# A two-layer graph network forward pass with neighbour lists

A Trainium2 kernel in Tile, and a series of changes to it. Each change is traced through the code, then its result is given.

The kernel handles 4096 nodes as 32 blocks of 128, in four quarters of eight. It loads the adjacency into mask tiles, packs it into words on the tensor engine, and takes 24 candidates for each row of a block with vector `max` and `match_replace`; these become neighbour lists, with a tail for longer rows. Sixteen units of two blocks gather neighbour rows, weigh them and sum them into a per-quarter tile `y`; the same unit or a later one adds each block's tail, `middle` turns finished groups into second-layer operands, and `acc` collects the output. The calls are gathered in `plan` with an estimated time, sorted by it, and issued with a priority; dependencies recorded in call order supply the semaphores, and pools with one to three buffers pace tile reuse.

## The inputs

The reference program's inputs, by name, type and shape:

~~~text
x: float32 [4096, 64]
adj: float32 [4096, 4096]
L0_gnn_weight: float32 [64, 64]
L0_gnn_bias: float32 [64]
L1_gnn_weight: float32 [64, 64]
L1_gnn_bias: float32 [64]
~~~

## The kernel

This version passes the check below. Parts that the changes do not touch are left out, as marked.

~~~python
import math
from contextlib import ExitStack
import numpy as np
import concourse.bass as bass
import concourse.tile as tile
from concourse import mybir
from concourse.masks import make_identity, make_lower_triangular
from concourse._compat import with_exitstack
F32 = mybir.dt.float32
BF16 = mybir.dt.bfloat16
F8 = mybir.dt.float8e4
AF = mybir.ActivationFunctionType
ALU = mybir.AluOpType
AX = mybir.AxisListType
PSUM = bass.MemoryType.PSUM
P = 128
LN_EPS = 1e-5
MIN_NORM = 1e-15
DEG_MIN = 1e-8
MAX_NEIGH = 100.0
CLIP2 = 2.0 * math.atanh(float(np.float32(1.0 - 1e-5)))
HALF_CLIP2 = float(np.float32(CLIP2 / 2.0))
CLIP2 = 2.0 * HALF_CLIP2
U_MIN = 2e-4
U_SLOPE = 2.0 * (2.0 / 3.0 - 8.0 / 15.0 * U_MIN)
Y_MIN = 2.0 ** -24
B_MIN = 1e-7
LN_SHIFT = 34
LN2 = math.log(2.0)
BIG = 128.0
W_SHIFT = 26
# ... lines 32 to 34 left out
QB = 8
GRP = 16
CAND = 24
ELL = 8
EXTRA = 8
TAILW = CAND - ELL + EXTRA
SUB = 40
REST = 64
TB = 2
MAXT = 3
ROW1 = 4096.0
NH = 2
W8_SHIFT = 14
ONE = 14
LD = 3
DIG = 5
CNT0 = 288
MAX_DEG = 30
TANH_LOW = 0.09
TANH_C = [-1 / 3, 2 / 15, -17 / 315, 62 / 2835, -1382 / 155925, 21844 / 6081075]
TANH_TOP = 20.0
# ... lines 56 to 66 left out
):
    nc = tc.nc
    N, D = x.shape
    NB = N // P
    SB = 4
    SW = SB * P
    NS = NB // SB
    DA = D + 2
    x_v = x.rearrange("(b p) c -> p b c", p=P)
    out_v = out.rearrange("(b p) c -> p b c", p=P)
    const = ctx.enter_context(tc.tile_pool(name="const", bufs=1))
    maskp = ctx.enter_context(tc.tile_pool(name="mask", bufs=1))
    vp = ctx.enter_context(tc.tile_pool(name="vp", bufs=1, space=bass.MemoryType.DRAM))
    nc.scalar.preload_act_table_set("natural_log_exp_and_others")
    ident = const.tile([P, P], F32, name="ident")
    make_identity(nc, ident)
    ones = const.tile([P, P], F32, name="ones")
    nc.vector.memset(ones, 1.0)
    shp_c = const.tile([P, 1], F32, name="shp_c")
    nc.vector.memset(shp_c, 0.5 * LN_SHIFT * LN2)
    shm_c = const.tile([P, 1], F32, name="shm_c")
    nc.vector.memset(shm_c, -0.5 * LN_SHIFT * LN2)
    low_c = const.tile([P, 1], F32, name="low_c")
    nc.vector.memset(low_c, U_SLOPE * U_MIN)
    one_deg = const.tile([P, D + 3], BF16, name="one_deg")
    nc.vector.memset(one_deg, 0.0)
    nc.vector.memset(one_deg[:, D + 2 : D + 3], 1.0)
    ident_b = const.tile([P, P], BF16, name="ident_b")
    nc.vector.tensor_copy(ident_b, ident)
    w0_sb = const.tile([D, D], F32, name="w0_sb")
    nc.scalar.dma_start(out=w0_sb, in_=w0)
    w1_sb = const.tile([D, D], F32, name="w1_sb")
    nc.scalar.dma_start(out=w1_sb, in_=w1)
    b0_sb = const.tile([P, D], F32, name="b0_sb")
    nc.scalar.dma_start(out=b0_sb, in_=b0.partition_broadcast(P))
    b1_sb = const.tile([P, D], F32, name="b1_sb")
    nc.scalar.dma_start(out=b1_sb, in_=b1.partition_broadcast(P))
    def cols(t, n=D):
        return t.unsqueeze(2).to_broadcast([t.shape[0], t.shape[1], n])
    def layernorm_relu(pool, xin, h, sq):
        mean = pool.tile([P, NB], F32, name="ln_mean")
        ve = pool.tile([P, NB], F32, name="ln_ve")
        r = pool.tile([P, NB], F32, name="ln_r")
        t = pool.tile([P, NB], F32, name="ln_t")
        nc.vector.tensor_reduce(mean, xin, AX.X, ALU.add)
        nc.vector.tensor_scalar(mean, mean, 1.0 / D, None, ALU.mult)
        nc.vector.tensor_tensor(h, xin, cols(mean), ALU.subtract)
        nc.scalar.activation(sq, h, AF.Square)
        nc.vector.tensor_reduce(ve, sq, AX.X, ALU.add)
        nc.vector.tensor_scalar(ve, ve, 1.0 / D, LN_EPS, ALU.mult, ALU.add)
        nc.scalar.activation(r, ve, AF.Ln)
        nc.scalar.activation(r, r, AF.Exp, scale=-0.5)
        nc.vector.tensor_tensor(t, r, r, ALU.mult)
        nc.vector.tensor_tensor(t, t, ve, ALU.mult)
        nc.vector.tensor_scalar(t, t, -0.5, 1.5, ALU.mult, ALU.add)
        nc.vector.tensor_tensor(r, r, t, ALU.mult)
        nc.vector.scalar_tensor_tensor(h, h, 0.0, cols(r), ALU.max, ALU.mult)
    masks = [maskp.tile([P, NB, SW], F8, name=f"mask{s}") for s in range(NS)]
    v_dram = vp.tile([N, D], F32, name="v_dram")
    with ExitStack() as l0:
        keep = l0.enter_context(tc.tile_pool(name="keep", bufs=1))
        hb = keep.tile([P, NB, DA + 1], F32, name="hb")
        lhs = keep.tile([DA, N], F32, name="lhs")
        bv = keep.tile([P, NB], F32, name="bv")
        ab = keep.tile([P, NB], F32, name="ab")
        rb = keep.tile([P, NB], F32, name="rb")
        sg = keep.tile([P, NB], F32, name="sg")
        nsg = keep.tile([P, NB], F32, name="nsg")
        kap = keep.tile([P, NB], F32, name="kap")
        with tc.tile_pool(name="prep", bufs=1) as prep, tc.tile_pool(
            name="prep_ps", bufs=2, space=PSUM
        ) as pps:
            xin = prep.tile([P, NB, D], F32, name="xin")
            nc.sync.dma_start(out=xin, in_=x_v)
            h = prep.tile([P, NB, D], F32, name="h")
            sq = prep.tile([P, NB, D], F32, name="sq")
            x2 = prep.tile([P, NB], F32, name="x2")
# ... lines 144 to 155 left out
            nc.vector.tensor_tensor(hb[:, :, 0:D], h, cols(rb), ALU.mult)
            nc.vector.tensor_tensor(hb[:, :, D : D + 1], x2.unsqueeze(2), rb.unsqueeze(2), ALU.mult)
            nc.vector.tensor_copy(hb[:, :, D + 1 : D + 2], rb.unsqueeze(2))
            nc.vector.memset(hb[:, :, DA : DA + 1], 0.0)
            for g in range(NS):
                tp = pps.tile([P, SW], F32, name="tp")
                for k in range(SB):
                    nc.tensor.transpose(tp[0:DA, bass.ts(k, P)], hb[:, g * SB + k, 0:DA], ident)
                nc.scalar.copy(lhs[:, bass.ts(g, SW)], tp[0:DA, :])
        adjp = l0.enter_context(tc.tile_pool(name="adjp", bufs=4))
        work = l0.enter_context(tc.tile_pool(name="work", bufs=4))
        work3 = l0.enter_context(tc.tile_pool(name="work3", bufs=3))
        work2 = l0.enter_context(tc.tile_pool(name="work2", bufs=2))
        side = l0.enter_context(tc.tile_pool(name="side", bufs=2))
        fin = l0.enter_context(tc.tile_pool(name="fin", bufs=1))
        ps_u = l0.enter_context(tc.tile_pool(name="ps_u", bufs=2, space=PSUM))
        ps_a = l0.enter_context(tc.tile_pool(name="ps_a", bufs=2, space=PSUM))
        ps_g = l0.enter_context(tc.tile_pool(name="ps_g", bufs=2, space=PSUM))
        ps_m = l0.enter_context(tc.tile_pool(name="ps_m", bufs=2, space=PSUM))
        def group(s):
            hb2 = fin.tile([P, SB, DA], F32, name="hb2")
# ... lines 177 to 180 left out
            tp = ps_m.tile([P, SW], F32, name="mi")
            for k in range(SB):
                nc.tensor.transpose(tp[0:DA, bass.ts(k, P)], hb2[:, k, :], ident)
            rhs = side.tile([DA, SW], F32, name="rhs")
            nc.scalar.copy(rhs, tp[0:DA, :])
            sp = ps_m.tile([P, SW], F32, name="mi")
            for k in range(SB):
                dg = fin.tile([P, P], F32, name="dg")
# ... lines 189 to 191 left out
            sgb = side.tile([P, SW], BF16, name="sgb")
            nc.scalar.copy(sgb, sp)
            return {
                "rhs": rhs,
                "sgb": sgb,
                "g": ps_g.tile([P, SW], F32, name="g"),
            }
        def load(s, j):
            a_sb = adjp.tile([P, SB, P], F32, name="a_sb")
            nc.sync.dma_start(
                out=a_sb,
                in_=adj[bass.ts(s, SW), bass.ts(j, P)].rearrange("(b p) f -> p b f", p=P),
            )
            return a_sb
        def distance(t):
            j, gr = t["j"], t["gr"]
            u_ps = ps_u.tile([P, SW], F32, name="u_ps")
# ... lines 209 to 211 left out
            t["u"] = u = work.tile([P, SW], F32, name="u")
            t["q"] = q = work3.tile([P, SW], F32, name="q")
            t["d"] = d = work3.tile([P, SW], F32, name="d")
            t["r"] = r = work.tile([P, SW], F32, name="r")
# ... lines 216 to 222 left out
        def sum_roots(t):
            nc.gpsimd.tensor_tensor(t["u"], t["u"], t["q"], ALU.add)
        def arcsinh(t):
            nc.scalar.activation(t["u"], t["u"], AF.Ln, bias=1.0, scale=2.0)
        def clip(t):
            j, u, q = t["j"], t["u"], t["q"]
            nc.vector.tensor_scalar(
                q, t["gr"]["sgb"], nsg[:, j : j + 1], HALF_CLIP2, ALU.mult, ALU.add
            )
            nc.vector.scalar_tensor_tensor(u, u, CLIP2, q, ALU.min, ALU.max)
        def weigh_edges(t):
            nc.gpsimd.tensor_tensor(t["r"], t["u"], t["r"], ALU.mult)
            nc.gpsimd.tensor_tensor(t["r"], t["r"], t["d"], ALU.add)
        def transpose(t):
            a_ps = ps_a.tile([P, SW], BF16, name="a_ps")
            upper = t["a"].bitcast(BF16)
            for k in range(SB):
                nc.tensor.transpose(a_ps[:, bass.ts(k, P)], upper[:, k, 1 : 2 * P : 2], ident_b)
            nc.scalar.activation(masks[t["s"]][:, t["j"], :], a_ps, AF.Copy, saturate=False)
        def aggregate(t):
            s, j, r = t["s"], t["j"], t["r"]
            at = masks[s][:, j, :]
            g = t["gr"]["g"][0 : DA + 1, :]
            nc.tensor.matmul(g, lhsT=one_deg, rhs=at, start=(j == 0), stop=False)
            nc.vector.tensor_tensor(r, at, r, ALU.mult)
            nc.tensor.matmul(g, lhsT=hb[:, j, :], rhs=r, start=False, stop=(j == NB - 1))
        def finish(s, gr):
            bs = bass.ts(s, SB)
            gs = fin.tile([DA + 1, SW], F32, name="gs")
            nc.scalar.copy(gs, gr["g"][0 : DA + 1, :])
            gp = ps_m.tile([P, SW], F32, name="mi")
            gpv = gp[:, 0 : SB * (DA + 1)].rearrange("p (k c) -> p k c", k=SB)
            for k in range(SB):
                nc.tensor.transpose(gpv[:, k, :], gs[:, bass.ts(k, P)], ident[0 : DA + 1, 0 : DA + 1])
            gc = fin.tile([P, SB, DA + 1], F32, name="gc")
            nc.vector.tensor_copy(gc, gpv)
            kd = fin.tile([P, SB], F32, name="kd")
            av = fin.tile([P, SB], F32, name="av")
            dt = fin.tile([P, SB], F32, name="dt")
            tmp = fin.tile([P, SB, D], F32, name="tmp")
            nc.vector.tensor_scalar(
                dt.unsqueeze(2), gc[:, :, DA : DA + 1], DEG_MIN, None, ALU.max
            )
            nc.vector.reciprocal(kd, dt)
# ... lines 267 to 270 left out
            nc.vector.tensor_tensor(
                av.unsqueeze(2), gc[:, :, D : D + 1], gc[:, :, D + 1 : D + 2], ALU.add
            )
            nc.vector.scalar_tensor_tensor(av, dt, -2.0, av, ALU.mult, ALU.add)
# ... lines 275 to 280 left out
            tp = ps_m.tile([P, SW], F32, name="mi")
            for k in range(SB):
                nc.tensor.transpose(tp[0:D, bass.ts(k, P)], tmp[:, k, :], ident)
            at = fin.tile([DA + 1, SW], F32, name="gs")
            nc.scalar.copy(at[0:D, :], tp[0:D, :])
            tr = ps_m.tile([P, SW], F32, name="mi")
            for k in range(SB):
# ... lines 288 to 294 left out
            nc.vector.tensor_tensor(
                tmp,
                tr[:, 0 : SB * D].rearrange("p (k c) -> p k c", k=SB),
                b0_sb.unsqueeze(1).to_broadcast([P, SB, D]),
                ALU.add,
            )
# ... lines 301 to 326 left out
    l1 = ctx.enter_context(tc.tile_pool(name="l1", bufs=1))
    x1 = l1.tile([P, NB, D], F32, name="x1")
    sup = l1.tile([P, NB, 2 * D], BF16, name="sup")
    sup3 = l1.tile([P, NB, D], BF16, name="sup3")
    tri_f = l1.tile([P, P], F32, name="tri_f")
    make_lower_triangular(nc, tri_f, val=1.0, diag=False)
    nc.vector.scalar_tensor_tensor(tri_f, ident, -BIG, tri_f, ALU.mult, ALU.add)
    before = l1.tile([P, P], BF16, name="before")
    nc.vector.tensor_copy(before, tri_f)
    rest = l1.tile([P, P], BF16, name="rest")
    nc.vector.tensor_scalar(rest, tri_f, -1.0, 1.0, ALU.mult, ALU.add)
    w_c = l1.tile([P, 1], F32, name="w_c")
    nc.vector.memset(w_c, -(BIG + W_SHIFT) * LN2)
    pair = l1.tile([P, D], F32, name="pair")
    nc.vector.tensor_tensor(pair, ident[:, 0:D], ident[:, D : 2 * D], ALU.add)
    rows = l1.tile([P, NB], mybir.dt.int32, name="rows")
    nc.gpsimd.iota(rows, pattern=[[P, NB]], base=0, channel_multiplier=1)
    with tc.tile_pool(name="mid", bufs=1) as mid, tc.tile_pool(name="mid2", bufs=2) as mid2, tc.tile_pool(
        name="mid_ps", bufs=2, space=PSUM
    ) as mps:
        nc.sync.dma_start(out=x1, in_=x_v)
        h = mid.tile([P, NB, D], F32, name="h1")
        sq = mid.tile([P, NB, D], F32, name="sq1")
        vn = mid.tile([P, NB], F32, name="vn")
        th = mid.tile([P, NB], F32, name="th")
        v_all = mid.tile([P, NB, D], F32, name="v_all")
# ... lines 353 to 369 left out
        for g in range(NS):
            bs = bass.ts(g, SB)
            tp = mps.tile([P, SW], F32, name="tp1")
            for k in range(SB):
                nc.tensor.transpose(tp[0:D, bass.ts(k, P)], h[:, g * SB + k, :], ident)
            ht = mid2.tile([D, SW], F32, name="ht")
            nc.scalar.copy(ht, tp[0:D, :])
            sp = mps.tile([P, SB, D], F32, name="sp1")
            for k in range(SB):
# ... lines 379 to 381 left out
            res = mid2.tile([P, SB, D], F32, name="res")
            nc.vector.tensor_copy(res, sp)
            parts = [sup[:, bs, 0:D], sup[:, bs, D : 2 * D], sup3[:, bs, :]]
            for n, part in enumerate(parts):
                nc.vector.tensor_copy(part, res)
                if n < 2:
                    nc.vector.tensor_tensor(res, res, part, ALU.subtract)
        nc.vector.tensor_tensor(x1, x1, b1_sb.unsqueeze(1).to_broadcast([P, NB, D]), ALU.add)
    wk = ctx.enter_context(tc.tile_pool(name="wk", bufs=8))
    fk = ctx.enter_context(tc.tile_pool(name="fk", bufs=2))
    def write(s, o_ps, pool):
        bs = bass.ts(s, SB)
        ot = fk.tile([P, SW], F32, name="ot")
        nc.scalar.mul(ot, o_ps, 2.0**W_SHIFT)
        rp = pool.tile([P, SW], F32, name=f"t{s % 4}")
# ... lines 397 to 401 left out
        o_sb = fk.tile([P, SB, D], F32, name="o_sb")
        nc.vector.tensor_tensor(o_sb, rpv, x1[:, bs, :], ALU.add)
        nc.sync.dma_start(out=out_v[:, bs, :], in_=o_sb)
    for half in range(2):
        with tc.tile_pool(name=f"ps_t{half}", bufs=1, space=PSUM) as ps_t, tc.tile_pool(
            name=f"ps_o{half}", bufs=1, space=PSUM
        ) as ps_o:
            groups = range(half * 4, half * 4 + 4)
            t_ps = {s: ps_t.tile([P, SW], F32, name=f"t{s % 4}") for s in groups}
            o_ps = {s: ps_o.tile([P, SW], F32, name=f"o{s % 4}") for s in groups}
            def gather(j, ws):
                for s, w in ws.items():
                    nc.tensor.matmul(
# ... lines 415 to 425 left out
            with tc.manual_schedule():
                prev = None
                for j in reversed(range(NB)):
# ... lines 429 to 437 left out
                    if prev is not None:
                        gather(*prev)
                    ws = {}
                    for s in groups:
                        ws[s] = wk.tile([P, SW], BF16, name="w")
# ... lines 443 to 453 left out
                    prev = (j, ws)
                gather(*prev)
            for s in groups:
                write(s, o_ps[s], ps_t)
# ... lines 458 to 468 left out
):
    nc = tc.nc
    N, D = x.shape
    NB = N // P
    NQ = NB // QB
    QR = QB * P
    DT = D + 1
    JH = NB // NH
    HC = N // NH
    NG = N // GRP
    GB = P // GRP
    NSL = 2 * ELL + MAXT * TB
    SB = 4
    SW = SB * P
# ... lines 483 to 485 left out
    def nodes(v, b, n):
        h, j = divmod(b, JH)
        return v[:, h, j : j + n, :]
    dram = ctx.enter_context(tc.tile_pool(name="dram", bufs=1, space=bass.MemoryType.DRAM))
    tab_d = dram.tile([N, DT], F32, name="tab_d")
    hp_d = dram.tile([P, NB, 3 * DT], BF16, name="hp_d")
    tl_d = [dram.tile([QB, P, TAILW], F32, name=f"tl_d{q}") for q in range(NQ)]
    ta_d = [dram.tile([P, SUB], F32, name=f"ta_d{q}") for q in range(NQ)]
    flag_d = dram.tile([1, 1], I32, name="flag_d")
    tab_v = tab_d.rearrange("(p b) c -> p b c", b=NB)
    with ExitStack() as fast:
        fast.enter_context(tc.block(name="lists", schedule_with_timeline_sim=True))
        const = fast.enter_context(tc.tile_pool(name="const", bufs=1))
        maskp = fast.enter_context(tc.tile_pool(name="mask", bufs=1))
        nc.scalar.preload_act_table_set("natural_log_exp_and_others")
        ident = const.tile([P, P], F32, name="ident")
        make_identity(nc, ident)
        ident_b = const.tile([P, P], BF16, name="ident_b")
        nc.vector.tensor_copy(ident_b, ident)
        shp_c = const.tile([P, 1], F32, name="shp_c")
        nc.vector.memset(shp_c, 0.5 * LN_SHIFT * LN2)
        shm_c = const.tile([P, 1], F32, name="shm_c")
        nc.vector.memset(shm_c, -0.5 * LN_SHIFT * LN2)
        w_c = const.tile([P, 1], F32, name="w_c")
        nc.vector.memset(w_c, (W8_SHIFT + 1) * LN2)
        b0_sb = const.tile([P, D], F32, name="b0_sb")
        nc.scalar.dma_start(out=b0_sb, in_=b0.partition_broadcast(P))
        b1_sb = const.tile([P, D], F32, name="b1_sb")
        nc.scalar.dma_start(out=b1_sb, in_=b1.partition_broadcast(P))
        w0_sb = const.tile([D, D], F32, name="w0_sb")
        nc.scalar.dma_start(out=w0_sb, in_=w0)
        w1_sb = const.tile([D, D], F32, name="w1_sb")
        nc.scalar.dma_start(out=w1_sb, in_=w1)
        w1n_sb = const.tile([D, D], F32, name="w1n_sb")
        nc.vector.tensor_scalar(w1n_sb, w1_sb, -1.0, None, ALU.mult)
        tri = const.tile([P, P], BF16, name="tri")
        ones_b = const.tile([P, P], BF16, name="ones_b")
        nc.vector.memset(ones_b, 1.0)
        last = const.tile([P, P], F8W, name="last")
        part_i = const.tile([P, 1], I32, name="part_i")
        nc.gpsimd.iota(part_i, pattern=[[0, 1]], base=0, channel_multiplier=1)
        grp_i = const.tile([P, 1], I32, name="grp_i")
        nc.vector.tensor_scalar(grp_i, part_i, GB - 1, None, ALU.bitwise_and)
        grp = const.tile([P, 1], F32, name="grp")
        nc.vector.tensor_copy(grp, grp_i)
        col8_i = const.tile([P, GB], I32, name="col8_i")
        nc.gpsimd.iota(col8_i, pattern=[[1, GB]], base=0, channel_multiplier=0)
        gm = const.tile([P, GB], F32, name="gm")
        nc.vector.tensor_scalar(gm, col8_i, grp, None, ALU.is_equal)
        pw_i = const.tile([P, 1], I32, name="pw_i")
# ... lines 536 to 538 left out
        pk = const.tile([P, 2, 32], BF16, name="pk")
        nc.vector.memset(pk, 0.0)
        nc.vector.tensor_scalar(pk[:, 0, 0:GB], gm, pw_i.bitcast(F32), None, ALU.mult)
        gn = const.tile([1, CNT0 + NH * 32], BF16, name="gn")
        ones_r = const.tile([1, P], BF16, name="ones_r")
        nc.vector.memset(ones_r, 1.0)
        ones_c = const.tile([P, 1], F32, name="ones_c")
        nc.vector.memset(ones_c, 1.0)
        row_b = const.tile([P, 1], F32, name="row_b")
        nc.vector.tensor_copy(row_b, part_i)
        nc.vector.tensor_scalar(row_b, row_b, ROW1, ROW1 - NG, ALU.mult, ALU.add)
        row128 = const.tile([P, P], BF16, name="row128")
        full = const.tile([P, NQ, 6], F32, name="full")
        nc.vector.memset(full, 0.0)
        bv = const.tile([P, NB], F32, name="bv")
        kap = const.tile([P, NB], F32, name="kap")
        srb = const.tile([P, NB], F32, name="srb")
        deg = const.tile([P, NB], F32, name="deg")
        ell_v = const.tile([P, NB, ELL], F32, name="ell_v")
        ell_i = const.tile([P, NB, ELL], I32, name="ell_i")
        tail_i = const.tile([P, NB, TB], I32, name="tail_i")
        tail_r = const.tile([P, NB, TB], F32, name="tail_r")
        acc = const.tile([P, NB, D], F32, name="acc")
        nc.scalar.copy(acc, b1_sb.unsqueeze(1).to_broadcast([P, NB, D]))
        def cols(t, n=D):
            return t.unsqueeze(2).to_broadcast([t.shape[0], t.shape[1], n])
        def layernorm_relu(pool, xin, h, sq):
            nb = xin.shape[1]
            mean = pool.tile([P, nb], F32, name="ln_mean")
            ve = pool.tile([P, nb], F32, name="ln_ve")
            r = pool.tile([P, nb], F32, name="ln_r")
            t = pool.tile([P, nb], F32, name="ln_t")
            nc.vector.tensor_reduce(mean, xin, AX.X, ALU.add)
            nc.vector.tensor_scalar(mean, mean, 1.0 / D, None, ALU.mult)
            nc.vector.tensor_tensor(h, xin, cols(mean), ALU.subtract)
            nc.scalar.activation(sq, h, AF.Square)
            nc.vector.tensor_reduce(ve, sq, AX.X, ALU.add)
            nc.vector.tensor_scalar(ve, ve, 1.0 / D, LN_EPS, ALU.mult, ALU.add)
            nc.scalar.activation(r, ve, AF.Ln)
            nc.scalar.activation(r, r, AF.Exp, scale=-0.5)
            nc.vector.tensor_tensor(t, r, r, ALU.mult)
            nc.vector.tensor_tensor(t, t, ve, ALU.mult)
            nc.vector.tensor_scalar(t, t, -0.5, 1.5, ALU.mult, ALU.add)
            nc.vector.tensor_tensor(r, r, t, ALU.mult)
            nc.vector.scalar_tensor_tensor(h, h, 0.0, cols(r), ALU.max, ALU.mult)
        def tanh_over(pool, s):
            rn, n, th, p = (pool.tile(list(s.shape), F32, name=f"th_{k}") for k in "rntp")
# ... lines 586 to 608 left out
        masks = [maskp.tile([P, NB, QR], F8W, name=f"mask{q}") for q in range(NQ)]
        adjp = fast.enter_context(tc.tile_pool(name="adjp", bufs=1))
        room = adjp.tile([P, LD * HC], F32, name="room")
        lst = fast.enter_context(tc.tile_pool(name="lst", bufs=1))
        prep = fast.enter_context(tc.tile_pool(name="prep", bufs=1))
        late2 = masks[NQ - 2].bitcast(F32).rearrange("p b c -> p (b c)")[:, 16 * QR // 4 :]
        gn_i = late2[0:1, 0:NG].bitcast(I32)
        nc.gpsimd.iota(
# ... lines 617 to 643 left out
        nc.vector.tensor_scalar(
            last,
            ident[:, P - 1 : P].to_broadcast([P, P]),
            2.0 ** (W8_SHIFT + 1),
            None,
            ALU.mult,
            saturate=False,
        )
        late = masks[NQ - 1].bitcast(F32).rearrange("p b c -> p (b c)")
        def part(at, n):
            return late[:, at : at + NB * n].rearrange("p (b c) -> p b c", c=n)
# ... lines 655 to 658 left out
        x2 = prep.tile([P, NB], F32, name="x2")
        ab = prep.tile([P, NB], F32, name="ab")
        sg = prep.tile([P, NB], F32, name="sg")
# ... lines 662 to 673 left out
        nc.gpsimd.dma_start(out=tab_v, in_=tab)
        hp = masks[NQ - 2].bitcast(BF16).rearrange("p b c -> p (b c)")[:, 0 : NB * 3 * DT]
        hp = hp.rearrange("p (b n c) -> p b n c", n=3, c=DT)
        for n in range(3):
# ... lines 678 to 681 left out
        gp = fast.enter_context(tc.tile_pool(name="gp", bufs=2))
        blk = fast.enter_context(tc.tile_pool(name="blk", bufs=1))
        blk2 = fast.enter_context(tc.tile_pool(name="blk2", bufs=2))
        yp = fast.enter_context(tc.tile_pool(name="yp", bufs=3))
        mid = fast.enter_context(tc.tile_pool(name="mid", bufs=1))
        ps_a = fast.enter_context(tc.tile_pool(name="ps_a", bufs=2, space=PSUM))
        ps_w = fast.enter_context(tc.tile_pool(name="ps_w", bufs=2, space=PSUM))
        ps_t = fast.enter_context(tc.tile_pool(name="ps_t", bufs=1, space=PSUM))
        ps_o = fast.enter_context(tc.tile_pool(name="ps_o", bufs=1, space=PSUM))
        ps_s = fast.enter_context(tc.tile_pool(name="ps_s", bufs=1, space=PSUM))
        ps_m = fast.enter_context(tc.tile_pool(name="ps_m", bufs=1, space=PSUM))
        EARLY = {"middle":30,"search":30,"fetch_words":30,"tail_rows":30,"differ":30,"weigh":30,"total":30,"total_tail":30,"ell_lists":30,"tail_split":20,"tail_first":20,"tail_second":20,"gather":30,"fetch":30}
        st = {}
        groups = [(0, 8), (8, 8), (16, 8), (24, 6), (30, 2)]
        sums = [(0, 16, (0, 1)), (16, 7, (2,)), (23, 6, (3,)), (29, 3, (4,))]
        def bf(at, n):
            return room[:, at : at + n // 2].bitcast(BF16)
        W3 = 3 * D
        sup, o = [], 0
        for c, (_, nb, _) in enumerate(sums):
            n = nb + (c == len(sums) - 1)
            sup.append(bf(o, n * W3).rearrange("p (b c) -> p b c", c=W3))
# ... lines 704 to 714 left out
        def load(rb, h, n):
# ... lines 716 to 723 left out
            a_ps = ps_a.tile([P, QB, P], BF16, name="a_ps")
# ... lines 725 to 737 left out
        def pack(rb, h, n):
            q, b = divmod(rb, QB)
            if h == 0 and n == 0:
                st["words", rb] = ps_w.tile([P, SW], F32, name="words")
# ... lines 742 to 762 left out
        def fetch_words(rb):
            st["wsb", rb] = lst.tile([P, NG], F32, name="wsb")
            nc.scalar.copy(st["wsb", rb], st["words", rb][:, 0:NG])
            if rb % 2 == 0:
                st["cn", rb // 2] = lst.tile([P, 2, NH * 32], F32, name="cn")
            nc.scalar.copy(
                st["cn", rb // 2][:, rb % 2, :], st["words", rb][:, CNT0 : CNT0 + 32 * NH]
            )
        def counts(rb):
            cn = st["cn", rb // 2].bitcast(I32).rearrange("p r (h f) -> p (r h) f", h=NH)
            dg = lst.tile([P, 2 * NH, P // 32, 32], I32, name="dg")
# ... lines 774 to 777 left out
            db = st["db", rb // 2] = lst.tile([P, 2 * NH, P], BF16, name="db")
# ... lines 779 to 785 left out
        def seeds(rb):
            q, b = divmod(rb, QB)
            db = st["db", rb // 2]
            rp = ps_t.tile([P, NH, 2, P], BF16, name="t")
# ... lines 790 to 792 left out
            rt = lst.tile([P, NH, 2 * P], BF16, name="rt")
            nc.scalar.copy(rt, rp.rearrange("p h r i -> p h (r i)"))
            t = ps_t.tile([P, NH, 2 * P], F32, name="t")
            nc.tensor.matmul(t[:, 0, :], lhsT=tri, rhs=rt[:, 0, :], start=True, stop=False)
# ... lines 797 to 803 left out
        def search(rb):
            q, b = divmod(rb, QB)
            if b == 0:
                st["cand", q] = lst.tile([P, QB, CAND], F32, name="cand")
            src = st["wsb", rb]
            for r in range(CAND // 8):
                top = st["cand", q][:, b, r * 8 : r * 8 + 8]
                nc.vector.max(out=top, in_=src)
                if r < CAND // 8 - 1:
                    nc.vector.match_replace(
                        out=src, in_to_replace=top, in_values=src, imm_value=0.0
                    )
        def ell_lists(rb, nb):
# ... lines 817 to 819 left out
            ci = lst.tile([P, 4, ELL], I32, name="ci4")[:, 0:nb]
            e = lst.tile([P, 4, ELL], I32, name="e4")[:, 0:nb]
            kk = lst.tile([P, 4, ELL], F32, name="kk4")[:, 0:nb]
            t = lst.tile([P, 4, ELL], F32, name="t4")[:, 0:nb]
# ... lines 824 to 830 left out
        def tail_split(q):
# ... lines 832 to 836 left out
            NC = QB * CAND
            scr = blk.tile([P, NSL, DT], F32, name="d").rearrange("p s c -> p (s c)")
# ... lines 839 to 862 left out
            ex = lst.tile([P, QB, EXTRA], F32, name="ex")
# ... lines 864 to 868 left out
            tl = lst.tile([P, QB, TAILW], F32, name="tl")
            NL = CAND - ELL
# ... lines 871 to 877 left out
        def tail_first(q):
            ti = lst.tile([P, 8 * TAILW], F32, name="tl")
# ... lines 880 to 882 left out
            ta = lst.tile([P, SUB], F32, name="ta")
# ... lines 884 to 891 left out
            tac = lst.tile([P, 4, SUB // 4], F32, name="tac")
            nc.vector.tensor_copy(tac, ta.rearrange("p (m k) -> p k m", k=4))
            nc.sync.dma_start(out=ta_d[q], in_=tac.rearrange("p k m -> p (k m)"))
        def tail_second(q):
            M = SUB // 4
            GW = P // 8
            tb_i = lst.tile([4 * QB, GW * M], F32, name="tb_i")
# ... lines 899 to 904 left out
            tb = lst.tile([4 * QB, REST], F32, name="tb")
# ... lines 906 to 913 left out
            lt = lst.tile([32, REST], F32, name="lt")
            nc.vector.transpose(lt, tb)
            lv = lt.rearrange("p (s t n b) -> p s n b t", s=2, t=TB, n=2)
            li = lst.tile([P, QB, TB], I32, name="li")
# ... lines 918 to 925 left out
        def fetch(u):
            rb = u["ell"]
            hi = blk2.tile([P, 2, DT], F32, name="hi")
            u["hi"] = hi[:, :, 1:DT]
            nc.scalar.dma_start(out=hi, in_=tab_v[:, rb : rb + 2, :])
            if u["tail"]:
                t0, nt = u["tail"]
                u["mr"] = blk.tile([P, MAXT * TB, P], F32, name="mr")
# ... lines 934 to 938 left out
        def gather(u):
            rb = u["ell"]
            g = u["g"] = gp.tile([P, NSL, DT], F32, name="g")
# ... lines 942 to 953 left out
        def tail_rows(u):
# ... lines 955 to 958 left out
            oh = u["oh"] = blk.tile([P, MAXT * TB, P], BF16, name="oh")
# ... lines 960 to 968 left out
            mp = ps_m.tile([P, MAXT * TB, P], BF16, name="mi")
            for k in range(nb):
                nc.tensor.transpose(mp[:, k, :], oh[:, k, :], ident_b)
            mt = u["mt"]
            nc.scalar.copy(mt[:, 0:nb], mp[:, 0:nb])
            sel = u["sel"] = ps_s.tile([P, MAXT * TB, DT], F32, name="sel")
            for k in range(nb):
# ... lines 976 to 984 left out
        def differ(u):
            g, rb, ns = u["g"], u["ell"], u["ns"]
            d = u["d"] = blk.tile([P, NSL, DT], F32, name="d")
            nc.vector.tensor_tensor(
                d[:, 0:E2, 0:D].rearrange("p (b s) c -> p b s c", b=2),
                g[:, 0:E2, 1:DT].rearrange("p (b s) c -> p b s c", b=2),
                u["hi"].unsqueeze(2).to_broadcast([P, 2, ELL, D]),
                ALU.subtract,
            )
            w = u["w"] = blk.tile([P, NSL], F32, name="w")
            nc.vector.tensor_tensor(
                w[:, 0:E2].rearrange("p (b s) -> p b s", b=2),
                g[:, 0:E2, 0].rearrange("p (b s) -> p b s", b=2),
                srb[:, rb : rb + 2].unsqueeze(2).to_broadcast([P, 2, ELL]),
                ALU.mult,
            )
# ... lines 1001 to 1006 left out
            rj = u["rj"] = blk.tile([P, NSL], F32, name="rj")
            wn = w[:, 0:ns]
            nc.scalar.activation(rj[:, 0:ns], wn, AF.Abs)
            s1 = u["s1"] = blk.tile([P, NSL], F32, name="s1")
            s2 = u["s2"] = blk.tile([P, NSL], F32, name="s2")
# ... lines 1012 to 1016 left out
        def weigh(u, stage):
            d, ns = u["d"], u["ns"]
            if stage == 0:
                for n in ("u", "q_", "r", "dd"):
                    u[n] = blk.tile([P, NSL], F32, name=n)
# ... lines 1022 to 1043 left out
        def total(u):
            d, rb, ns, r = (u[k] for k in ("d", "ell", "ns", "r"))
            q, b = divmod(rb, QB)
            if b == 0:
                st["y", q] = yp.tile([P, QB, DT], F32, name="y")
            if ns > E2:
# ... lines 1050 to 1055 left out
                ag = u["ag"] = ps_s.tile([P, MAXT * TB, DT], F32, name="sel")
# ... lines 1057 to 1068 left out
            for n in (4, 2, 1):
                dst = sv[:, :, 0:n] if n > 1 else st["y", q][:, b : b + 2, :].unsqueeze(2)
                nc.vector.tensor_tensor(dst, sv[:, :, 0:n], sv[:, :, n : 2 * n], ALU.add)
        def total_tail(u):
            if u["tail"]:
                t0, nt = u["tail"]
                q, b = divmod(t0, QB)
                y = st["y", q][:, b : b + nt, :]
                nc.vector.tensor_tensor(y, y, u["ag"][:, 0:nt], ALU.add)
        def transposed(src, ht):
            n = src.shape[1]
            tp = ps_o.tile([P, SW], F32, name="o")
            for k in range(n):
                nc.tensor.transpose(tp[0:D, bass.ts(k, P)], src[:, k, :], ident)
            nc.scalar.copy(ht[:, 0 : n * P], tp[0:D, 0 : n * P])
        def middle(m, stage):
            b0, nb = groups[m]
# ... lines 1086 to 1091 left out
            if stage == 0:
# ... lines 1093 to 1098 left out
                kd = mid.tile([P, QB], F32, name="kd")[:, 0:nb]
                ka = mid.tile([P, QB], F32, name="ka")[:, 0:nb]
# ... lines 1101 to 1108 left out
            elif stage == 1:
                ht = hx[m % 2][0][0:D, :]
                sp = st["sp", m] = ps_t.tile([P, QB, D], F32, name="t")
                nc.tensor.matmul(
                    sp[:, 0:nb, :],
                    lhsT=ones_f,
                    rhs=b0_sb[D : D + 1].unsqueeze(1).to_broadcast([1, nb, D]),
                    start=True,
                    stop=True,
# ... lines 1118 to 1126 left out
            elif stage == 2:
                vn = mid.tile([P, QB], F32, name="vn")[:, 0:nb]
# ... lines 1129 to 1134 left out
                layernorm_relu(mid, xq, v, hq)
                nc.vector.tensor_tensor(acc[:, bs, :], acc[:, bs, :], xq, ALU.add)
            else:
                c = [m in s[2] for s in sums].index(True)
                for g in range(0, nb, SB):
# ... lines 1140 to 1142 left out
                    h, j = divmod(b0 + g, JH)
                    todo = [
                        (b0 + g + k, ht[:, bass.ts(k, P)], ht[:, bass.ts(k + 1, P)])
                        for k in range(n)
                        if j + k
                    ]
                    if j == 0:
                        nc.scalar.copy(ht_first, ht[:, P : 2 * P])
                        if h == 0:
                            nc.vector.memset(ht_shift[:, 0:1], 0.0)
                    if j + n == JH:
                        if h:
                            nc.scalar.copy(ht_shift[:, 0:1], ht_shift[:, P : P + 1])
                        nc.scalar.copy(ht_shift[:, 1:], ht[:, n * P : (n + 1) * P])
                        todo.append((b0 + g + n, ht_shift[:, 0:P], ht_first))
                        if h:
                            todo.append((NB + 1, ht_shift[:, 1:], None))
                    sp = ps_t.tile([P, 6, D], F32, name="t")
                    for k, (_, one, two) in enumerate(todo):
                        nc.tensor.matmul(
                            sp[:, k, :], lhsT=one, rhs=w1_sb, start=True, stop=two is None
# ... lines 1164 to 1168 left out
                    if b0 + g + n < NB:
                        nc.scalar.copy(ht[:, 0:P], ht[:, n * P : (n + 1) * P])
                    nt = len(todo)
                    at0 = todo[0][0] - 1 - sums[c][0]
                    dst = sup[c][:, at0 : at0 + nt, :]
                    left = sp[:, 0:nt, :]
                    res = hx[m % 2][0][:, 0 : nt * D].rearrange("p (b c) -> p b c", c=D)
                    for k in range(3):
                        part = dst[:, :, k * D : k * D + D]
                        nc.scalar.copy(part, left)
                        if k < 2:
                            nc.vector.tensor_tensor(res, left, part, ALU.subtract)
                        left = res
        def step(q, j):
            m = masks[q].bitcast(I16).rearrange("p (h j) i -> p h j i", h=NH)
            nc.vector.tensor_tensor(m[:, :, j, :], m[:, :, j, :], m[:, :, j - 1 if j else JH - 1, :], ALU.add)
        def collect(c, p, n):
            b0, nb, _ = sums[c]
            end = c == len(sums) - 1
            o = ps_a.tile([P, 2, 2 * P], F32, name="a_ps")
# ... lines 1189 to 1201 left out
            red = lst.tile([P, 2, D], F32, name="wsb")
            nc.vector.tensor_reduce(
                red, o[:, :, 0:W3].rearrange("p k (n c) -> p k c n", n=3), AX.X, ALU.add
            )
            a = acc[:, p * QB + 2 * n : p * QB + 2 * n + 2, :].rearrange("p k c -> p (k c)")
            nc.vector.scalar_tensor_tensor(
                a, red.rearrange("p k c -> p (k c)"), 2.0**-W8_SHIFT, a, ALU.mult, ALU.add
            )
        def write(p, n):
            b = p * QB + n * SB
            nc.sync.dma_start(out=nodes(out_v, b, SB), in_=acc[:, b : b + SB, :])
        plan = []
        def at(when, fn, *args):
            plan.append((when, len(plan), fn, args))
        T0, TLOAD = 6.0, 7.0
        TLOADED = T0 + TLOAD * NB
        def loaded(rb):
            return T0 + TLOAD * (rb + 1)
        for rb in range(NB):
            for n in range(4):
                t = T0 + TLOAD * (rb + n / 4)
                at(t, load, rb, n // 2, n % 2)
                at(t + TLOAD / 4 * 1.3, pack, rb, n // 2, n % 2)
            at(loaded(rb) + 1.0, fetch_words, rb)
            at(loaded(rb) + 2.0, search, rb)
            if rb % 2:
                at(loaded(rb) + 5.5, counts, rb - 1)
                at(loaded(rb) + 8.0, seeds, rb - 1)
                nl = 2 if rb < QB else 4
                if (rb + 1) % nl == 0:
                    at(loaded(rb) + 5.0, ell_lists, rb + 1 - nl, nl)
        for q in range(NQ):
            t = loaded(q * QB + QB - 1) + 6.0
            at(t, tail_split, q)
            at(t + 12.0, tail_first, q)
            at(t + 20.0, tail_second, q)
        tails = {4: (0, 3), 5: (3, 3), 6: (6, 2)}
        for q in range(1, NQ):
            for n, (b, m) in enumerate(((0, 3), (3, 3), (6, 2))):
                tails[4 + 3 * q + n] = (q * QB + b, m)
        units = [{"ell": 2 * n, "tail": tails.get(n)} for n in range(NB // 2)]
        t = 46.0
        u_fetch = 0.0
        SH = 6.0
        ready, todo = {}, []
        for n, u in enumerate(units):
            lists = u["ell"] + 2 if u["ell"] < QB else (u["ell"] // 4 + 1) * 4
            start = max(t, loaded(lists - 1) + 6.0)
            took = 1.26 * (E2 + (u["tail"][1] * TB if u["tail"] else 0))
            t = start + took
            at(u_fetch, fetch, u)
            at(start, gather, u)
            z = start + SH
            u_fetch = z + 3.0
            at(z, tail_rows, u)
            at(z + 1.0, differ, u)
            at(z + 4.0, weigh, u, 0)
            at(z + 5.0, weigh, u, 1)
            at(z + 6.0, weigh, u, 2)
            at(z + 7.0, total, u)
            at(z + 8.0, total_tail, u)
            for k, (m, z0) in enumerate(todo):
                at(max(z, TLOADED + 4.0 + 12.0 * m) + z0, middle, m, k % 4)
            todo = []
            for m, (g0, nb) in enumerate(groups):
                if u["tail"] and m not in ready and g0 + nb <= sum(u["tail"]):
                    todo += [(m, z0) for z0 in (1.5, 4.5, 5.5, 7.5)]
                    ready[m] = t + 30.0
        for k, (m, z0) in enumerate(todo):
            at(z + 9.0 + z0, middle, m, k % 4)
        made = {}
        for p in range(NQ):
            t = loaded(p * QB + QB - 1) + 12.0
            for j in range(JH - 1):
# ... lines 1276 to 1278 left out
        pairs = sorted(
            (max([ready[m] for m in sums[c][2]] + [made[p]]), c, p)
            for c in range(len(sums))
            for p in range(NQ)
        )
        t = TLOADED
        left = {p: len(sums) for p in range(NQ)}
        for when, c, p in pairs:
            t = max(t, when)
# ... lines 1288 to 1294 left out
        for when, _, fn, args in sorted(plan, key=lambda e: e[:2]):
            early = EARLY.get(fn.__name__, 0.0)
            tc.cur_priority = base + int(1000 * max(when - early, 0.0))
            fn(*args)
        tc.cur_priority = base + 1000000
        fm = mid.tile([P, 1], F32, name="fm")
        nc.vector.tensor_reduce(fm, full, AX.XY, ALU.max)
        nc.vector.tensor_scalar(fm, fm, 1.0, None, ALU.is_ge)
        fp = ps_m.tile([P, 1], F32, name="mi")
        nc.tensor.matmul(fp[0:1, :], lhsT=fm, rhs=ones_c, start=True, stop=True)
        fi = mid.tile([1, 1], I32, name="fi")
# ... lines 1306 to 1310 left out
_INS = ["x", "adj", "L0_gnn_weight", "L0_gnn_bias", "L1_gnn_weight", "L1_gnn_bias"]
def kernel(**inputs):
# ... lines 1313 to 1316 left out
    for name in _INS:
        a = np.ascontiguousarray(inputs[name])
        arrays[f"in_{name}"] = a
        args.append(
            nc.dram_tensor(f"in_{name}", a.shape, mybir.dt.from_np(a.dtype), kind="ExternalInput").ap()
        )
    args.append(nc.dram_tensor("out_0", (4096, 64), F32, kind="ExternalOutput").ap())
# ... lines 1324 to 1328 left out
~~~

## The check

Each version is built for the chip and then run in the instruction-level simulator with its race detector on. The run must end, and the outputs must be finite and agree with the reference within bounds. A version can fail by a data race (a PSUM bank conflict among them), a semaphore race, a deadlock, NaN or inf, wrong values, a read of memory that it has not written, or a refusal by the build. The simulator fills memory that was never written with NaN and refuses most reads of bytes that still belong to an earlier tile. Tile gives a tile its slot at its first write; tiles of one tag take their slots in the order in which the code first writes them, while other ready work may be reordered; a deadlock over slots is found when the kernel is built.

## Change 1, to the kernel above

~~~diff
--- before.py
+++ after.py
@@ -690,7 +690,7 @@
         ps_o = fast.enter_context(tc.tile_pool(name="ps_o", bufs=1, space=PSUM))
         ps_s = fast.enter_context(tc.tile_pool(name="ps_s", bufs=1, space=PSUM))
         ps_m = fast.enter_context(tc.tile_pool(name="ps_m", bufs=1, space=PSUM))
-        EARLY = {"middle":30,"search":30,"fetch_words":30,"tail_rows":30,"differ":30,"weigh":30,"total":30,"total_tail":30,"ell_lists":30,"tail_split":20,"tail_first":20,"tail_second":20,"gather":30,"fetch":30}
+        EARLY = {"middle":30,"search":30,"fetch_words":30,"tail_rows":30,"differ":30,"weigh":30,"total":30,"total_tail":30,"ell_lists":30,"tail_split":30,"tail_first":30,"tail_second":30,"gather":30,"fetch":30}
         st = {}
         groups = [(0, 8), (8, 8), (16, 8), (24, 6), (30, 2)]
         sums = [(0, 16, (0, 1)), (16, 7, (2,)), (23, 6, (3,)), (29, 3, (4,))]
~~~

The change raises the EARLY lead of `tail_split`, `tail_first` and `tail_second` from 20 to 30, which lowers their `tc.cur_priority` values and leaves the order of calls alone. Two things are to be checked: whether `scr` and the `d` of `differ` can take turns in their one `blk` slot without a deadlock, and whether `tail_first` reads `tl_d[q]` only after `tail_split` has filled it.

`scr` takes the tag `d` in `blk`, which has `bufs=1`, and so does the `d` of `differ`. Calls run in the order of `sorted(plan, key=lambda e: e[:2])`, that is by `when`; the lead enters only `tc.cur_priority`. `tail_split` stands at 68, 124, 180 and 236. A unit's `d` is written at `z + 1.0` and handed to `total` at `z + 7.0`. The spans on either side of those four points are 53–59 and 73.16–79.16, 113.48–119.48 and 133.64–139.64, 161.36–167.36 and 189.08–195.08, 214.28–220.28 and 242–248. None contains a `tail_split`, so each owner's uses precede the next owner's first write, and no owner waits on a later one.

`tl_d` holds one DRAM tile per `q`, so no quarter reuses another's bytes. `tail_first` is called 12.0 after `tail_split`; for `q` = 0 the priorities are `base` plus 38000 and then 50000. The read is recorded after the write of the same tile, which yields a wait on the write's completion. A smaller priority number cannot remove that wait.

Verdict: it passes the check.

Result: the version passed the check.

## Change 2, to the kernel above

~~~diff
--- before.py
+++ after.py
@@ -42,6 +42,7 @@
 REST = 64
 TB = 2
 MAXT = 3
+FIRST_TAIL = 3
 ROW1 = 4096.0
 NH = 2
 W8_SHIFT = 14
@@ -1235,15 +1236,15 @@
             at(t, tail_split, q)
             at(t + 12.0, tail_first, q)
             at(t + 20.0, tail_second, q)
-        tails = {4: (0, 3), 5: (3, 3), 6: (6, 2)}
-        for q in range(1, NQ):
+        tails = {}
+        for q in range(NQ):
             for n, (b, m) in enumerate(((0, 3), (3, 3), (6, 2))):
-                tails[4 + 3 * q + n] = (q * QB + b, m)
+                tails[FIRST_TAIL + 3 * q + n] = (q * QB + b, m)
         units = [{"ell": 2 * n, "tail": tails.get(n)} for n in range(NB // 2)]
         t = 46.0
         u_fetch = 0.0
         SH = 6.0
-        ready, todo = {}, []
+        ready, todo, tails_done = {}, [], 0
         for n, u in enumerate(units):
             lists = u["ell"] + 2 if u["ell"] < QB else (u["ell"] // 4 + 1) * 4
             start = max(t, loaded(lists - 1) + 6.0)
~~~

The change attaches the tails of every `q` to units starting at `FIRST_TAIL` = 3, one unit earlier than before, and adds a variable `tails_done`. Two things are to be checked: whether `tail_second` has written a tail's lists before `gather` uses them, and whether `total` has written every row of `st["y", q]` that `total_tail` adds to and `middle` reads.

`tail_second` stands 26.0 after a quarter's last load: 88, 144, 200 and 256. The first units with a tail of each `q` are now 3, 6, 9 and 12, and their `fetch` calls stand at 95.32, 170.92, 251.56 and 332.2, each with its `gather` later. Every list is therefore written in call order before it is used.

`total` of unit n writes two rows, `st["y", q][:, b : b + 2, :]`. Unit 12 has `ell` 24, so it opens the `y` of `q` = 3 and writes rows 0 and 1. Its tail is now `(24, 3)`, and `total_tail` reads rows 0 to 2. Row 2 is block 26, which `total` of unit 13 writes: that call stands at 389.12, against 362.4 for the reading one.

`yp` has `bufs=3` and this is the fourth `y`, so row 2 still holds an earlier quarter's bytes and the read is refused. On a chip unit 13 would then overwrite the row and lose its tail sum. Units 13 and 14 repeat the fault, and `middle` of groups 3 and 4 also runs too early, but unit 12 comes first.

Verdict: it reads memory that it has not written, or goes out of bounds.

Result: the version read memory that it had not written, or went out of bounds.

~~~text
RuntimeError: Attempt to read data for sbuf tensor y_6548 (id: 450) accessed memory that's potentially conflicting with
  - y_1071 (line 1049, id: 98)
~~~

## Change 3, to the kernel above

~~~diff
--- before.py
+++ after.py
@@ -559,7 +559,6 @@
         tail_i = const.tile([P, NB, TB], I32, name="tail_i")
         tail_r = const.tile([P, NB, TB], F32, name="tail_r")
         acc = const.tile([P, NB, D], F32, name="acc")
-        nc.scalar.copy(acc, b1_sb.unsqueeze(1).to_broadcast([P, NB, D]))
         def cols(t, n=D):
             return t.unsqueeze(2).to_broadcast([t.shape[0], t.shape[1], n])
         def layernorm_relu(pool, xin, h, sq):
@@ -1235,10 +1234,12 @@
             at(t, tail_split, q)
             at(t + 12.0, tail_first, q)
             at(t + 20.0, tail_second, q)
-        tails = {4: (0, 3), 5: (3, 3), 6: (6, 2)}
-        for q in range(1, NQ):
+        tails = {}
+        for q in range(NQ - 1):
             for n, (b, m) in enumerate(((0, 3), (3, 3), (6, 2))):
-                tails[4 + 3 * q + n] = (q * QB + b, m)
+                tails[3 + 3 * q + n] = (q * QB + b, m)
+        for n in range(NB // 2 - QB // 2, NB // 2):
+            tails[n] = (2 * n, 2)
         units = [{"ell": 2 * n, "tail": tails.get(n)} for n in range(NB // 2)]
         t = 46.0
         u_fetch = 0.0
~~~

The change removes the copy of `b1_sb` into `acc`, moves the tails of all but the last `q` one unit earlier, and gives the last four units their own two blocks as tails. Two things are to be checked: whether `total` writes each row of `st["y", q]` before `total_tail` adds to it, and whether `acc` holds the bias before `middle` adds `xq` to it.

`total` of unit n writes blocks 2n and 2n+1 at `z + 7.0`, and `total_tail` follows at `z + 8.0`. Units 3 to 11 carry tails ending at blocks 2, 5, 7, 10, 13, 15, 18, 21 and 23, while the blocks written by then reach 7, 9, 11, 13, 15, 17, 19, 21 and 23. Units 12 to 15 carry `(2 * n, 2)`, exactly the two rows that the same unit has just written. Every row exists before it is added to.

`acc` is a `[P, NB, D]` tile of `const`, 8192 bytes per partition. The removed `nc.scalar.copy` filled all of it at its declaration. Group 0 becomes ready at unit 5, and its stage 2 is called at 234 + 5.5 = 239.5. There `nc.vector.tensor_tensor(acc[:, bs, :], acc[:, bs, :], xq, ALU.add)` takes `acc` as an input as well as the output, and that input has no earlier write. The simulator stops on the unwritten bytes. `collect` also adds onto `acc`, but for its first sum it needs groups 0 and 1, so it comes later. The bias that the copy carried is lost too, a fault that only the output would show.

Verdict: it reads memory that it has not written, or goes out of bounds.

Result: the version read memory that it had not written, or went out of bounds.

~~~text
RuntimeError: Attempt to read data for sbuf tensor acc_139 (id: 40) accessed memory that's uninitialized
~~~

## Change 4, to the kernel above

~~~diff
--- before.py
+++ after.py
@@ -1235,10 +1235,12 @@
             at(t, tail_split, q)
             at(t + 12.0, tail_first, q)
             at(t + 20.0, tail_second, q)
-        tails = {4: (0, 3), 5: (3, 3), 6: (6, 2)}
-        for q in range(1, NQ):
+        tails = {}
+        for q in range(NQ - 1):
             for n, (b, m) in enumerate(((0, 3), (3, 3), (6, 2))):
-                tails[4 + 3 * q + n] = (q * QB + b, m)
+                tails[3 + 3 * q + n] = (q * QB + b, m)
+        for n in range(NB // 2 - QB // 2, NB // 2):
+            tails[n] = (2 * n, 2)
         units = [{"ell": 2 * n, "tail": tails.get(n)} for n in range(NB // 2)]
         t = 46.0
         u_fetch = 0.0
~~~

The change moves the tails of all but the last `q` one unit earlier and gives each of the last four units its own two blocks as its tail. Two things are to be checked: whether `total` writes each row of `st["y", q]` before `total_tail` adds to it, and whether each group's `middle` stages come after the `total_tail` calls covering its blocks.

`total` of unit n writes blocks 2n and 2n+1 at `z + 7.0`, and `total_tail` follows at `z + 8.0`. Units 3 to 11 carry tails ending at blocks 2, 5, 7, 10, 13, 15, 18, 21 and 23; by then the blocks written reach 7, 9, 11, 13, 15, 17, 19, 21 and 23. Units 12 to 15 carry `(2 * n, 2)`, the pair just written. Units 10 and 11 have no row to spare, yet each row is written before it is added to.

A group enters `todo` once `g0 + nb <= sum(u["tail"])`, and its `middle` calls are placed by the next unit. Groups 0 to 4 are covered at units 5, 8, 11, 14 and 15, where `total_tail` stands at 175.92, 256.56, 337.2, 412.8 and 438. Their stage 0 calls stand at 235.5, 275.26, 355.9, 431.5 and 440.5, the last from the loop after the units. All come later.

The lists are in time as well: `tail_second` for `q` = 0 to 3 stands at 88, 144, 200 and 256, and `fetch` of units 3, 6, 9 and 12 at 95.32, 170.92, 251.56 and 332.2.

Verdict: it passes the check.

Result: the version passed the check.
